# Layer-3 count product: the last source block moves from three bf16 parts to two float32r parts, with new operand tiles in the index buffer's space

A Trainium2 kernel in raw Bass, reviewed for correctness before it was run.

## The reference

~~~python
import numpy as np
import jax
import jax.numpy as jnp
def _softmax(x, axis=-1):
    return jax.nn.softmax(x, axis=axis)
def _gelu(x):
    return jax.nn.gelu(x, approximate=True)
def _silu(x):
    return jax.nn.silu(x)
def _sigmoid(x):
    return jax.nn.sigmoid(x)
def _layernorm(x, axis=-1, eps=1e-05):
    m = jnp.mean(x, axis=axis, keepdims=True)
    v = jnp.var(x, axis=axis, keepdims=True)
    return (x - m) / jnp.sqrt(v + eps)
def _scatter_add(tgt, idx, src, axis=0):
    return tgt.at[idx].add(src)
def _segment_sum(src, seg, n):
    return jax.ops.segment_sum(src, seg, n)
kernel_name = 'mk_gnn_preln_d4_gnn_r8_87c4cf'
def setup_inputs(seed: int=0):
    np.random.seed(seed)
    _w = jnp.asarray
    def _rec_inputs():
        import jax
        import jax.numpy as jnp
        _gk = jax.random.key(seed)
        x = -0.000202 + 1 * jax.random.normal(jax.random.fold_in(_gk, 1), (6250, 128), jnp.float32)
        _s = jax.random.randint(jax.random.fold_in(_gk, 2), (100000,), 0, 6250, jnp.int32)
        _d = jax.random.randint(jax.random.fold_in(_gk, 3), (100000,), 0, 6250, jnp.int32)
        _loop = jnp.arange(6250, dtype=jnp.int32)
        src = jnp.concatenate([_s, _d, _loop])
        dst = jnp.concatenate([_d, _s, _loop])
        _o = jnp.argsort(dst, stable=True)
        src = src[_o]
        dst = dst[_o]
        edge_attr_128 = -6.74381e-05 + 0.999835 * jax.random.normal(jax.random.fold_in(_gk, 13), (206250, 128), jnp.float32)
        edge_attr_2 = -0.000414295 + 0.999828 * jax.random.normal(jax.random.fold_in(_gk, 14), (206250, 2), jnp.float32)
        edge_weight = jax.random.uniform(jax.random.fold_in(_gk, 16), (206250,), jnp.float32, 0.0, 1)
        return (x, src, dst, edge_attr_128, edge_attr_2, edge_weight)
    x, src, dst, edge_attr_128, edge_attr_2, edge_weight = _rec_inputs()
    def _L0_gnn_setup():
        import jax, jax.numpy as jnp
        import numpy as np
        N_NODES = 6250
        key = jax.random.key(seed)
        k1, k2, k3, k4 = jax.random.split(key, 4)
        features = jax.random.normal(k1, (N_NODES, 128), dtype=jnp.float32)
        edge_weight = jax.random.uniform(k2, (100000,), dtype=jnp.float32)
        edge_src = jax.random.randint(k3, (100000,), 0, N_NODES, dtype=jnp.int64)
        edge_dst = jax.random.randint(k4, (100000,), 0, N_NODES, dtype=jnp.int64)
        return {'features': features, 'edge_weight': edge_weight, 'edge_src': edge_src, 'edge_dst': edge_dst}
    _L0_gnn_all = _L0_gnn_setup()
    _L0_gnn_in = {k: v for k, v in _L0_gnn_all.items() if k in ()}
    del _L0_gnn_all
    def _L1_gnn_setup():
        import jax, jax.numpy as jnp
        import numpy as np
        N_NODES = 6250
        N_EDGES = 100000
        IN_DIM = 128
        OUT_DIM = 128
        EDGE_DIM = 2
        LN_EPS = 1e-05
        key = jax.random.key(seed)
        ks = jax.random.split(key, 8)
        s = lambda fan_in: 1.0 / np.sqrt(fan_in)
        x = jax.random.normal(ks[0], (N_NODES, IN_DIM), dtype=jnp.float32)
        edge_attr = jax.random.normal(ks[1], (N_EDGES, EDGE_DIM), dtype=jnp.float32)
        mW1 = jax.random.normal(ks[2], (2 * IN_DIM + EDGE_DIM, OUT_DIM), dtype=jnp.float32) * s(2 * IN_DIM + EDGE_DIM)
        mb1 = jnp.zeros((OUT_DIM,), jnp.float32)
        mW2 = jax.random.normal(ks[3], (OUT_DIM, OUT_DIM), dtype=jnp.float32) * s(OUT_DIM)
        mb2 = jnp.zeros((OUT_DIM,), jnp.float32)
        uW1 = jax.random.normal(ks[4], (IN_DIM + OUT_DIM, OUT_DIM), dtype=jnp.float32) * s(IN_DIM + OUT_DIM)
        ub1 = jnp.zeros((OUT_DIM,), jnp.float32)
        uW2 = jax.random.normal(ks[5], (OUT_DIM, OUT_DIM), dtype=jnp.float32) * s(OUT_DIM)
        ub2 = jnp.zeros((OUT_DIM,), jnp.float32)
        gamma = jnp.ones((OUT_DIM,), jnp.float32)
        beta = jnp.zeros((OUT_DIM,), jnp.float32)
        edge_index = jax.random.randint(ks[6], (2, N_EDGES), 0, N_NODES, dtype=jnp.int64 if jax.config.jax_enable_x64 else jnp.int32)
        return {'x': x, 'edge_attr': edge_attr, 'mW1': mW1, 'mb1': mb1, 'mW2': mW2, 'mb2': mb2, 'uW1': uW1, 'ub1': ub1, 'uW2': uW2, 'ub2': ub2, 'gamma': gamma, 'beta': beta, 'edge_index': edge_index}
    _L1_gnn_all = _L1_gnn_setup()
    _L1_gnn_in = {k: v for k, v in _L1_gnn_all.items() if k in ('mW1', 'mb1', 'mW2', 'mb2', 'uW1', 'ub1', 'uW2', 'ub2', 'gamma', 'beta')}
    del _L1_gnn_all
    def _L2_gnn_setup():
        import jax, jax.numpy as jnp
        import numpy as np
        N_NODES = 6250
        N_EDGES = 100000
        HIDDEN = 128
        key = jax.random.key(seed)
        k1, k2, k3, k4, k5, k6 = jax.random.split(key, 6)
        stdv = 1.0 / np.sqrt(HIDDEN)
        h = jax.random.normal(k1, (N_NODES, HIDDEN), dtype=jnp.float32)
        edge_src = jax.random.randint(k2, (N_EDGES,), 0, N_NODES, dtype=jnp.int32)
        edge_dst = jax.random.randint(k3, (N_EDGES,), 0, N_NODES, dtype=jnp.int32)
        edge_val = jax.random.uniform(k4, (N_EDGES,), dtype=jnp.float32)
        weight = jax.random.uniform(k5, (HIDDEN, HIDDEN), dtype=jnp.float32, minval=-stdv, maxval=stdv)
        bias = jax.random.uniform(k6, (HIDDEN,), dtype=jnp.float32, minval=-stdv, maxval=stdv)
        return {'h': h, 'edge_src': edge_src, 'edge_dst': edge_dst, 'edge_val': edge_val, 'weight': weight, 'bias': bias}
    _L2_gnn_all = _L2_gnn_setup()
    _L2_gnn_in = {k: v for k, v in _L2_gnn_all.items() if k in ('weight', 'bias')}
    del _L2_gnn_all
    def _L3_gnn_setup():
        import jax, jax.numpy as jnp
        import numpy as np
        N = 12500
        E = 78125
        D = 128
        L = 3
        NUM_GRAPHS = 512
        LN_EPS = 1e-05
        def _layernorm(x, g, b):
            mu = jnp.mean(x, axis=-1, keepdims=True)
            var = jnp.mean(jnp.square(x - mu), axis=-1, keepdims=True)
            return (x - mu) * jax.lax.rsqrt(var + LN_EPS) * g + b
        key = jax.random.key(seed)
        ks = jax.random.split(key, 14)
        h = jax.random.normal(ks[0], (N, D), dtype=jnp.float32)
        h_edge_attr = jax.random.normal(ks[1], (E, D), dtype=jnp.float32)
        batch = jnp.sort(jax.random.randint(ks[2], (N,), 0, NUM_GRAPHS))
        edge_index = jax.random.randint(ks[3], (2, E), 0, N)
        s = 0.02
        W1 = jax.random.normal(ks[4], (L, D, D), dtype=jnp.float32) * s
        b1 = jnp.zeros((L, D), dtype=jnp.float32)
        g1 = jnp.ones((L, D), dtype=jnp.float32)
        be1 = jnp.zeros((L, D), dtype=jnp.float32)
        W2 = jax.random.normal(ks[5], (L, D, D), dtype=jnp.float32) * s
        b2 = jnp.zeros((L, D), dtype=jnp.float32)
        g2 = jnp.ones((L, D), dtype=jnp.float32)
        be2 = jnp.zeros((L, D), dtype=jnp.float32)
        return {'h': h, 'h_edge_attr': h_edge_attr, 'batch': batch, 'edge_index': edge_index, 'W1': W1, 'b1': b1, 'g1': g1, 'be1': be1, 'W2': W2, 'b2': b2, 'g2': g2, 'be2': be2}
    _L3_gnn_all = _L3_gnn_setup()
    _L3_gnn_in = {k: v for k, v in _L3_gnn_all.items() if k in ('W1', 'b1', 'g1', 'be1', 'W2', 'b2', 'g2', 'be2')}
    del _L3_gnn_all
    return {'x': x, 'src': src, 'dst': dst, 'edge_attr_128': edge_attr_128, 'edge_attr_2': edge_attr_2, 'edge_weight': edge_weight, 'L1_gnn_mW1': _L1_gnn_in['mW1'], 'L1_gnn_mb1': _L1_gnn_in['mb1'], 'L1_gnn_mW2': _L1_gnn_in['mW2'], 'L1_gnn_mb2': _L1_gnn_in['mb2'], 'L1_gnn_uW1': _L1_gnn_in['uW1'], 'L1_gnn_ub1': _L1_gnn_in['ub1'], 'L1_gnn_uW2': _L1_gnn_in['uW2'], 'L1_gnn_ub2': _L1_gnn_in['ub2'], 'L1_gnn_gamma': _L1_gnn_in['gamma'], 'L1_gnn_beta': _L1_gnn_in['beta'], 'L2_gnn_weight': _L2_gnn_in['weight'], 'L2_gnn_bias': _L2_gnn_in['bias'], 'L3_gnn_W1': _L3_gnn_in['W1'], 'L3_gnn_b1': _L3_gnn_in['b1'], 'L3_gnn_g1': _L3_gnn_in['g1'], 'L3_gnn_be1': _L3_gnn_in['be1'], 'L3_gnn_W2': _L3_gnn_in['W2'], 'L3_gnn_b2': _L3_gnn_in['b2'], 'L3_gnn_g2': _L3_gnn_in['g2'], 'L3_gnn_be2': _L3_gnn_in['be2']}
def reference(x, src, dst, edge_attr_128, edge_attr_2, edge_weight, L1_gnn_mW1, L1_gnn_mb1, L1_gnn_mW2, L1_gnn_mb2, L1_gnn_uW1, L1_gnn_ub1, L1_gnn_uW2, L1_gnn_ub2, L1_gnn_gamma, L1_gnn_beta, L2_gnn_weight, L2_gnn_bias, L3_gnn_W1, L3_gnn_b1, L3_gnn_g1, L3_gnn_be1, L3_gnn_W2, L3_gnn_b2, L3_gnn_g2, L3_gnn_be2):
    import jax
    import jax.numpy as jnp
    def _L0_gnn_ref(features, edge_weight, edge_src, edge_dst):
        import jax, jax.numpy as jnp
        import numpy as np
        N_NODES = 6250
        msgs = edge_weight[:, None] * features[edge_src]
        out = jax.ops.segment_sum(msgs, edge_dst, num_segments=N_NODES)
        return out
    def _L1_gnn_ref(x, edge_attr, mW1, mb1, mW2, mb2, uW1, ub1, uW2, ub2, gamma, beta, edge_index):
        import jax, jax.numpy as jnp
        import numpy as np
        N_NODES = 6250
        N_EDGES = 100000
        IN_DIM = 128
        OUT_DIM = 128
        EDGE_DIM = 2
        LN_EPS = 1e-05
        num_nodes = x.shape[0]
        src, dst = (edge_index[0], edge_index[1])
        msg_in = jnp.concatenate([x[src], x[dst], edge_attr], axis=-1)
        msgs = jnp.maximum(msg_in @ mW1 + mb1, 0.0) @ mW2 + mb2
        agg = jax.ops.segment_sum(msgs, dst, num_segments=num_nodes)
        cnt = jax.ops.segment_sum(jnp.ones((dst.shape[0],), x.dtype), dst, num_segments=num_nodes)
        agg = agg / jnp.clip(cnt, 1.0)[:, None]
        upd_in = jnp.concatenate([x, agg], axis=-1)
        upd = jnp.maximum(upd_in @ uW1 + ub1, 0.0) @ uW2 + ub2
        upd = upd + x
        mu = jnp.mean(upd, axis=-1, keepdims=True)
        var = jnp.mean(jnp.square(upd - mu), axis=-1, keepdims=True)
        return (upd - mu) * jax.lax.rsqrt(var + LN_EPS) * gamma + beta
    def _L2_gnn_ref(h, edge_src, edge_dst, edge_val, weight, bias):
        import jax, jax.numpy as jnp
        import numpy as np
        N_NODES = 6250
        N_EDGES = 100000
        HIDDEN = 128
        support = jnp.matmul(h, weight)
        msgs = edge_val[:, None] * support[edge_src]
        out = jax.ops.segment_sum(msgs, edge_dst, num_segments=N_NODES)
        out = out + bias
        out = jax.nn.relu(out)
        return out
    def _L3_gnn_ref(h, h_edge_attr, batch, edge_index, W1, b1, g1, be1, W2, b2, g2, be2):
        import jax, jax.numpy as jnp
        import numpy as np
        N = 12500
        E = 78125
        D = 128
        L = 3
        NUM_GRAPHS = 512
        LN_EPS = 1e-05
        def _layernorm(x, g, b):
            mu = jnp.mean(x, axis=-1, keepdims=True)
            var = jnp.mean(jnp.square(x - mu), axis=-1, keepdims=True)
            return (x - mu) * jax.lax.rsqrt(var + LN_EPS) * g + b
        src = edge_index[0]
        dst = edge_index[1]
        n = h.shape[0]
        for l in range(W1.shape[0]):
            msg = h[src] + h_edge_attr
            agg = jax.ops.segment_sum(msg, dst, num_segments=n)
            out = agg + h
            z = _layernorm(out @ W1[l].T + b1[l], g1[l], be1[l])
            z = jax.nn.gelu(z, approximate=False)
            z = _layernorm(z @ W2[l].T + b2[l], g2[l], be2[l])
            h = jax.nn.gelu(z + h, approximate=False)
        return h
    edge_index = jnp.stack([src, dst])
    batch0 = jnp.zeros((6250,), jnp.int32)
    h = jnp.maximum(_layernorm(x, axis=-1), 0.0)
    x = x + _L0_gnn_ref(h, edge_weight, src, dst)
    h = jnp.maximum(_layernorm(x, axis=-1), 0.0)
    x = x + _L1_gnn_ref(h, edge_attr_2, L1_gnn_mW1, L1_gnn_mb1, L1_gnn_mW2, L1_gnn_mb2, L1_gnn_uW1, L1_gnn_ub1, L1_gnn_uW2, L1_gnn_ub2, L1_gnn_gamma, L1_gnn_beta, edge_index)
    h = jnp.maximum(_layernorm(x, axis=-1), 0.0)
    x = x + _L2_gnn_ref(h, src, dst, edge_weight, L2_gnn_weight, L2_gnn_bias)
    h = jnp.maximum(_layernorm(x, axis=-1), 0.0)
    x = x + _L3_gnn_ref(h, edge_attr_128, batch0, edge_index, L3_gnn_W1, L3_gnn_b1, L3_gnn_g1, L3_gnn_be1, L3_gnn_W2, L3_gnn_b2, L3_gnn_g2, L3_gnn_be2)
    return x
_drawn_inputs = setup_inputs
def setup_inputs(seed=0):
    import zlib
    import numpy as np
    out = dict(_drawn_inputs(seed))
    spreads = {'L1_gnn_mb1': (0.0, 0.8),
     'L1_gnn_mb2': (0.0, 0.8),
     'L1_gnn_ub1': (0.0, 0.646),
     'L1_gnn_ub2': (0.0, 0.373),
     'L1_gnn_gamma': (1.0, 0.2),
     'L1_gnn_beta': (0.0, 0.416),
     'L3_gnn_b1': (0.0, 0.8),
     'L3_gnn_g1': (1.0, 0.2),
     'L3_gnn_be1': (0.0, 0.752),
     'L3_gnn_b2': (0.0, 0.1),
     'L3_gnn_g2': (1.0, 0.539),
     'L3_gnn_be2': (0.0, 0.48)}
    factors = {'edge_attr_2': 8.0, 'L2_gnn_bias': 8.0}
    for name, (base, spread) in spreads.items():
        noise = np.random.default_rng([zlib.crc32(name.encode()), seed]).standard_normal(out[name].shape)
        drawn = base * np.exp(spread * noise) if base else spread * noise
        out[name] = jnp.asarray(drawn.astype(out[name].dtype))
    for name, factor in factors.items():
        out[name] = (out[name] * factor).astype(out[name].dtype)
    return out
~~~

## The kernel before

This version passed the check below.

Parts that the change does not touch are left out, as marked.

~~~python
from contextlib import ExitStack
import concourse.bass as bass
from concourse import mybir
FP32 = mybir.dt.float32
I32 = mybir.dt.int32
ALU = mybir.AluOpType
ACT = mybir.ActivationFunctionType
ENG = mybir.EngineType
NODES = 6250
EDGES = 206250
F = 128
P = 128
BLOCKS = -(-NODES // P)
LAST = NODES - (BLOCKS - 1) * P
TILES = -(-EDGES // P)
TG = -(-TILES // P)
EROWS = TG * P * P
BSTEPS = 35
STEPS = 1712
ESTEPS = BLOCKS * BSTEPS
SG = -(-STEPS // P)
TROWS = SG * P
U = 16
QUAD = 4
QUADS = U // QUAD
AHEAD = 2 * QUAD
BODIES = STEPS // U
SLOTS = 8
PARTS = 3
KA = 2 * PARTS * PARTS
STAGED = 1 + 4 * BODIES
EPS = 1e-5
FAR = 1 << 20
LAYERS = 3
CHUNK = 4
CHUNKS = BLOCKS // CHUNK
C1 = CHUNKS + 1
WN = 2
WCOLS = WN * BLOCKS
WPB = P // WN
WINDOWS = BLOCKS * WPB
WG = -(-WINDOWS // P)
QW = 4
RING = 4
BANKS = 3
WSLOT = 2 * P
GROUPS = WPB // QW
HW = 8
HOTS = WPB // HW
HSLOTS = 3
WPAD = 4 * -(-WCOLS // 4)
BF16 = mybir.dt.bfloat16
NP = BLOCKS * P
HALF = P // WN
RUN = HALF + 1
SUP = 2 * P
SUPS = EROWS // SUP
WCH = 5
WGC = WG // WCH
SIZES = [QUAD] * (BSTEPS // QUAD) + [BSTEPS % QUAD]
QB = len(SIZES)
QN = BLOCKS * QB
EQ = 3
GATHERS = [sum(SIZES[m % QB] for m in range(n % EQ, n + 1, EQ)) for n in range(QN)]
DONE = [(b + 1) * QB for b in range(BLOCKS)]
BLOCK_DONE = {n: b for b, n in enumerate(DONE)}
EARLY_CHUNKS = 11
LAG = {"counted": 1, "mean": 1, "x_row": 4, "turned": 2, "agg": 3, "agg_turned": 5, "hidden": 6, "out": 7, "t_aggr": 8, "x_new": 10, "x_norm": 12,
       "new_turned": 14, "support": 15}
POSITIONS = QN + LAG["support"] + 4
EWN = 6
SPREAD = [2, 1, 1, 2, 1, 1, 2, 1, 1]
OF_BLOCK = sum(SPREAD)
FIRST_GROUPS = 6
GROUPS_OF, GROUP_POS, GROUPS_AT = [], [], {}
# ... lines 76 to 82 left out
RINGED = [k for k, (_c, _d) in enumerate(GROUPS_OF) if _d < BLOCKS - 1]
SUMS_OF_CHUNK = -(-BLOCKS // CHUNK)
LAST_SRC = EARLY_CHUNKS * CHUNK
FSRC = BLOCKS - LAST_SRC
FWINS = -(-BLOCKS // 2)
FW_FIRST = 7
FW_SLOT = [0, 1, 2, 3, 4, 5, 6, 7, 8, 9, 3, 4, 5, 6, 7, 8, 9, 5, 6, 7, 8, 9, 7, 8, 9]
FW_USE = [FW_SLOT[:w].count(FW_SLOT[w]) for w in range(FWINS)]
FW_BEFORE = [max([v for v in range(w) if FW_SLOT[v] == FW_SLOT[w]], default=None) for w in range(FWINS)]
COUNTS_BEHIND = 4
PARTS_AT = {b * QB - 6: b for b in range(1, BLOCKS)}
ENDS_IN = {(b + 1) * QB - 1: b for b in range(BLOCKS)}
WINDOW_LOADS = {}
# ... lines 96 to 110 left out
NODE_USES = uses("support", "new_turned", "hidden", "agg_turned", "turned")
SUM_USES = uses("out", "agg")
ALL_NODE_USES = len(NODE_USES)
LOOPED = {name: (2 - (1 + lag // QB), FIRST_GROUPS + (EARLY_CHUNKS - 1) * CHUNK - (1 + lag // QB)) for name, lag in LAG.items()}
assert WCH * WGC == WG and BODIES * U == STEPS and CHUNKS * CHUNK + 1 == BLOCKS and CHUNKS % 2 == 0 and EROWS >= EDGES + BSTEPS * P
assert TROWS >= max(ESTEPS, TILES + BLOCKS - 1) and STEPS % U == 0 and STEPS >= TILES + BLOCKS - 1
def build_gnn(nc, x, rec, dst_rows, ends, sup_ends, attr128, attr2, mW1, mb1, mW2, mb2, uW1, ub1, uW2, ub2, gamma, beta,
              W2g, bias2g, L3W1T, L3b1, L3g1, L3be1, L3W2T, L3b2, L3g2, L3be2, out):
    ctx = ExitStack()
    with ctx:
        def sb(name, shape, dt=FP32):
            return ctx.enter_context(nc.sbuf_tensor(name, shape, dt))
        def sem(name):
            return ctx.enter_context(nc.semaphore(name))
        flag_tab = nc.dram_tensor("flag_tab", (1, 1), I32).ap()
        weight_mat = nc.dram_tensor("weight_mat", (BLOCKS, P, NP), FP32).ap()
        count_mat = nc.dram_tensor("count_mat", (BLOCKS, P, NP), BF16).ap()
        step_tab = nc.dram_tensor("step_tab", (2, AHEAD + TROWS), I32).ap()
        body_tab = nc.dram_tensor("body_tab", (2, BODIES + 1, 32), I32).ap()
        blk_row, start_row = body_tab[0], body_tab[1]
        rel_tab = nc.dram_tensor("rel_tab", (1, TROWS * P), BF16).ap()
        at_tab = nc.dram_tensor("at_tab", (TROWS, KA, P), BF16).ap()
        x_tab = nc.dram_tensor("x_tab", (NP, F), FP32).ap()
        tables = [nc.dram_tensor(f"table{k}", (NODES, F), FP32).ap() for k in range(2)]
        X = sb("X", [P, BLOCKS, F])
        H = sb("H", [P, BLOCKS, F])
        ACC = sb("ACC", [P, BLOCKS, 2 * F + 1])
        T1 = sb("T1", [P, BLOCKS, F])
        BIG = sb("BIG", [P, 2 * NP])
        HT = BIG[:, 0:NP]
# ... lines 141 to 149 left out
        assert at == 11280
        G = G_.rearrange("p (s f) -> p s f", f=F)
        HE = HE_.rearrange("p (s f) -> p s f", f=2 * F + 1)
        DT = DT_.rearrange("p (s f) -> p s f", f=QUAD * P)
        D = [D_[:, k * P:(k + 1) * P] for k in range(U)]
        DTB = DT_.bitcast(BF16).rearrange("p (s f) -> p s f", f=QUAD * P)
        RELB = RELB_.bitcast(BF16).rearrange("p (q e) -> p q e", e=QUAD * P)
        A18 = A18_.bitcast(BF16).rearrange("p (q e) -> p q e", e=QUAD * P)
        BODY = sb("BODY", [P, 2, 32], I32)
        SRC = sb("SRC", [P, TROWS + U], mybir.dt.uint16)
        REL_WT = sb("REL_WT", [P, 2 * NP // 4])
        REL = REL_WT[:, 0:TROWS // 2].bitcast(BF16)
        WT = REL_WT[:, TROWS // 2:TROWS // 2 + TROWS]
        IDX = sb("IDX", [P, 3, U], I32)
        QUAD_IDX = IDX[:, 0, :].rearrange("p (q u) -> p q u", u=QUAD)
        ACCB = ACC[:, :, 0:PARTS * F // 2].bitcast(BF16)
        STEP_IDX = D_[:, EQ * QUAD * P:EQ * QUAD * P + 3 * BSTEPS].bitcast(I32).rearrange("p (k s) -> p k s", s=BSTEPS)
        BODYf = BODY[:, :, :].rearrange("p k s -> p (k s)")
        T1f = T1[:, :, :].rearrange("p b f -> p (b f)")
        ACCf = ACC[:, :, :].rearrange("p b f -> p (b f)")
        LO = T1f[:, 0:WINDOWS // 2].bitcast(BF16)
        CODE = T1f[:, WINDOWS // 2:WINDOWS].bitcast(BF16)
        WW = BIG[:, 2 * NP - WINDOWS:2 * NP]
        TD = ACCf[:, 0:WG * SUP]
        RB = ACCf[:, 0:WG * WN * RUN * 3].rearrange("p (g j c r) -> p g j c r", j=WN, c=RUN, r=3)
        TJ = BIG[:, 0:WGC * SUPS].rearrange("p (k c) -> p k c", c=SUPS)
        DLBI = BIG[:, WGC * SUPS:(WGC + 1) * SUPS].bitcast(I32)
        DLB = BIG[:, (WGC + 1) * SUPS:(WGC + 2) * SUPS]
        LOF = BIG[:, 0:WG * P].rearrange("p (g j c) -> p g j c", j=WN, c=HALF)
        CODEF = BIG[:, WG * P:2 * WG * P].rearrange("p (g j c) -> p g j c", j=WN, c=HALF)
        WF = T1f[:, NP - WG * P:NP].rearrange("p (g j c) -> p g j c", j=WN, c=HALF)
        HOT = (1 + PARTS) * HW * WPAD // 2
# ... lines 182 to 185 left out
        OA_ = T1f[:, WINDOWS + HOT:WINDOWS + HOT + HSLOTS * HW * P // 2]
        assert WINDOWS + HOT + HSLOTS * HW * P // 2 <= NP
        OA = OA_.bitcast(BF16).rearrange("p (s w c) -> p s w c", s=HSLOTS, w=HW)
        OH = [flat.bitcast(BF16).rearrange("p (k w c) -> p k w c", k=1 + PARTS, w=HW) for flat in (OH0_, OH1_, WT[:, 0:HOT])]
        WST = WST_.bitcast(BF16).rearrange("p (a k w j) -> p a k w j", a=2, k=2 + PARTS, w=WPB)
        RELH0 = WG * WN * RUN * 3
        RELH = ACCf[:, RELH0:RELH0 + TROWS // 2].bitcast(BF16).rearrange("p (g c) -> p g c", c=P)
        AT = T1f[:, NP - SG * 2 * P:NP]
        ATv = AT.rearrange("p (g e c) -> p g e c", e=P, c=2)
        PT = BIG[:, 2 * NP - SG * PARTS * P:2 * NP].bitcast(BF16).rearrange("p (g k e) -> p g k e", k=2 * PARTS, e=P)
        WB = [ACCf[:, k * NP:(k + 1) * NP] for k in range(2)]
        CB = [HT.bitcast(BF16)[:, k * NP:(k + 1) * NP] for k in range(2)]
        WIN = [BIG[:, (1 - k) * NP:(2 - k) * NP] for k in range(2)]
        def of_parts(flat):
            return flat[:, 0:3 * NP // 2].bitcast(BF16).rearrange("p (b k f) -> p b k f", k=3, f=F)
        HP = [of_parts(BIG), of_parts(ACCf)]
        CIN = [REL_WT[:, 0:NP // 2].bitcast(BF16), BIG[:, 3 * NP // 2:2 * NP].bitcast(BF16), ACCf[:, 3 * NP // 2:2 * NP].bitcast(BF16)]
        NODE = sb("NODE", [P, 12, F])
        NB_O, NB_OT, NB_Z, NB_ZT, NB_Y, NB_S = ([NODE[:, 2 * k + par, :] for par in range(2)] for k in range(6))
        OLD_T, NEW_T, MEAN_B, OLD_B, MEAN_T, AGG_B = (NODE[:, k, :] for k in (0, 1, 2, 3, 10, 11))
        X_ROW = [NODE[:, 4 + par, :] for par in range(2)]
        HIDDEN_T, NEW_B = (D_[:, EQ * QUAD * P + (k + 2) * P - 16:EQ * QUAD * P + (k + 3) * P - 16] for k in range(2))
        EW = [WT[:, k * CHUNK * P:(k + 1) * CHUNK * P] for k in range(3)]
        EW += [BIG[:, 11280 + k * CHUNK * P:11280 + (k + 1) * CHUNK * P] for k in range(2)]
        EW += [NODE[:, 6:6 + CHUNK, :].rearrange("p k f -> p (k f)")]
        LAST_EW = REL_WT[:, TROWS // 2 + 3 * CHUNK * P:TROWS // 2 + 4 * CHUNK * P]
        assert len(EW) == EWN and TROWS // 2 + 4 * CHUNK * P <= 2 * NP // 4
        FW = [BIG[:, w * 2 * FSRC * P:(w + 1) * 2 * FSRC * P] for w in range(FW_FIRST)]
        FW += [BIG[:, 3 * NP // 2 + w * 2 * FSRC * P:3 * NP // 2 + (w + 1) * 2 * FSRC * P] for w in range(2)]
        FW += [NODE[:, 0:2 * FSRC, :].rearrange("p k f -> p (k f)")]
        REST = SRC[:, 0:2 * F].bitcast(FP32)
        NODEf = NODE[:, :, :].rearrange("p k f -> p (k f)")
        taken = [0]
        def early(n, dt=FP32):
            at, taken[0] = taken[0], taken[0] + n
            assert taken[0] <= 12 * F
            return NODEf[:, at:at + n].bitcast(dt) if dt != FP32 else NODEf[:, at:at + n]
        ident = sb("ident", [P, P])
        iota = sb("iota", [P, P])
        iotai = T1[:, 1, :].bitcast(I32)
        ones = sb("ones", [P, P])
# ... lines 227 to 256 left out
        WS = early(2 * WPB).rearrange("p (k w) -> p k w", w=WPB)
# ... lines 258 to 279 left out
        ST = sb("ST", [P, BLOCKS, 6])
        MV = sb("MV", [P, BLOCKS, 2])
# ... lines 282 to 285 left out
        RS = BIG[:, 2 * NP - SG * 3 * P:2 * NP].rearrange("p (g c r) -> p g c r", c=P, r=3)
        RELF = BIG[:, 0:SG * P].rearrange("p (g c) -> p g c", c=P)
        SRCF = BIG[:, SG * P:2 * SG * P].rearrange("p (g c) -> p g c", c=P)
        cmp = T2[:, 2 * SG * P:2 * SG * P + SG * (BLOCKS - 1)].rearrange("p (g b) -> p g b", b=BLOCKS - 1)
        assert 2 * SG * P + SG * (BLOCKS - 1) <= NP
        PP = [ctx.enter_context(nc.psum_tensor(f"ps{k}", [P, 1024], FP32)) for k in range(4)]
        PS = [PP[k // 2][:, k % 2 * 512:(k % 2 + 1) * 512] for k in range(8)]
# ... lines 293 to 350 left out
        t_std, xr_used = sem("t_std_ready"), sem("x_row_used")
        xn_aggr, xn_std, xn_norm, newh = sem("new_x_mean_var_ready"), sem("new_x_std_ready"), sem("new_x_scale_ready"), sem("new_h_ready")
        counts_ready, node_step, t_aggr = general_sum, general_hot, general_staged
        (q_high, q_rest, q_mid, q_parts), (block_out, group_added), PASSED = (sT_sb, agg_sb, aT_sb, o_sb), (sup_sb, u_sb), 1
        quad_summed, (group_summed, GROUPS0) = sum_ready, (general_slots, SLOTS)
        (edges_ready, EDGES_READY), (edges_ps, EDGES_PS) = (cmp_ready, TG + 1), (tau_ready, 2)
        means_ready, node_ps, node_free, dsum_ps, dsum_free = s_ready, sT_ps, aT_ps, u_ps, sup_ps
        xrow_in = [agg_ps, o_ps]
        ew_in = general_gathered[0:EWN]
        (last_ew_in, LAST_EW0) = (x_in, 32)
        fw_edge = [None] * 4 + [len(RINGED) - EWN + j for j in range(EWN)]
        fw_in = [general_out, general_gathered[EWN], general_gathered[EWN + 1], general_init] + [ew_in[k % EWN] for k in fw_edge[4:]]
        fw_base = [0] * 4 + [16 * (k // EWN + 1) for k in fw_edge[4:]]
        gathered, GATHERED0 = chunk_in[0:QUADS], 16 * WGC * (WN + 1)
        attr_in = [sem(f"attr_in{k}") for k in range(QUADS)]
        copied = (hT_sb, p_sb, q_sb, sT_sb, agg_sb, aT_sb, u_sb, o_sb, sup_sb)
        def chunks(eng, body):
            with eng.Fori(0, CHUNKS // 2) as i:
                body(i * 2, CHUNK, 0)
# ... lines 370 to 386 left out
        def due(n, name, body):
            b = BLOCK_DONE.get(n - LAG[name])
            if b is not None:
                body(b)
        def wait_alone(eng, signal, value):
            eng.wait_ge(signal, value)
            eng.sem_inc(waits_passed, 1)
        def node_store(eng, dram, array, signal):
            eng.dma_start(dram[0:(BLOCKS - 1) * P, :].rearrange("(b p) f -> p b f", p=P),
                          array[:, 0:BLOCKS - 1, :]).then_inc(signal, 16)
            eng.dma_start(dram[(BLOCKS - 1) * P:NODES, :], array[0:LAST, BLOCKS - 1, :]).then_inc(signal, 16)
        def registers(engine, row, i, top, lag=0, n=U):
            _, values = nc.values_load_multi_w_load_instructions(
# ... lines 400 to 429 left out
        def same_buffer(l, v):
            if not isinstance(v, int) or v >= 2:
                return l * BLOCKS + (v - 1)
            return l * BLOCKS - v if l else None
        def reused(eng, signal, l, v):
            if same_buffer(l, v) is not None:
                eng.wait_ge(signal, same_buffer(l, v))
        def sizes():
            return [(c, CHUNK if c < CHUNKS else 1, c % 2) for c in range(C1)]
        UPDATE_SLOTS = C1 + 9
# ... lines 440 to 451 left out
        HT_PS = counts(C1, ("old", 0), ("new", 8))
        HT_SB = counts(C1 + 1, ("old", 0), ("new", 8))
        ROWS = counts(0, ("mean", 0), ("h", 1), ("x", 3), ("bias", 8))
        AGGR = counts(12, ("x", 6), ("t", 4))
        STD = counts(2, ("t", 5), ("x", 7), ("t_normed", 5))
        NORM = counts(2, ("t", 5), ("x", 7))
# ... lines 458 to 461 left out
        EARLY = NP // (CHUNK * 3 * F // 2)
# ... lines 463 to 477 left out
        ONE = 2 * F
        TABLE_PIECES = 5
        WCOPIES = 3 * -(-WG // 4)
        block = ctx.enter_context(nc.Block())
        @block.sync
        def _(sp):
# ... lines 484 to 524 left out
            def load_counts():
                def load(l, b, k):
                    sp.dma_start(CIN[k], count_mat[b, :, :]).then_inc(cblk_in[k], 16)
                sp.wait_ge(fin_ps, FIN0 + BLOCKS)
                load(0, 1, 1)
# ... lines 530 to 532 left out
                for l in range(LAYERS):
                    if l:
                        sp.wait_ge(csum_ps, l * BLOCKS)
                        load(l, 2, 0)
                        sp.wait_ge(csum_ps, l * BLOCKS + 2)
                        load(l, 3, 1)
                    with sp.Fori(2 if l else 1, BLOCKS // 2) as i:
                        for par in range(2):
                            sp.wait_ge(csum_ps, l * BLOCKS + (i * 2 + par - 1))
                            load(l, i * 2 + par, par)
                    sp.wait_ge(csum_ps, l * BLOCKS + BLOCKS - 2)
                    load(l, BLOCKS - 1, 0)
                    if l + 1 < LAYERS:
# ... lines 546 to 548 left out
                        load(l + 1, 0, 2)
                        sp.wait_ge(csum_ps, l * BLOCKS + BLOCKS - 1)
                        load(l + 1, 1, 1)
            def general_table(array, signal, count):
                wait_alone(sp, signal, count)
                node_store(sp, tables[0], array, general_out)
            sp.wait_ge(h_ready, C1)
# ... lines 556 to 566 left out
            sp.wait_ge(acc_ready, 3)
            def attr_rows(i, q, first):
                sp.wait_ge(slots_free, i * U + (q + 1) * QUAD)
                for u in range(q * QUAD, (q + 1) * QUAD):
# ... lines 571 to 607 left out
            def edge_loads():
# ... lines 609 to 611 left out
                for n in range(POSITIONS):
# ... lines 613 to 621 left out
                    if n == 2 * QB:
                        sp.wait_ge(q_sb, C1 + 1)
                        layer_loads(0)
                sp.wait_ge(quad_summed, QN)
                for w in range(FW_FIRST + 1):
                    final_window(w)
# ... lines 628 to 631 left out
                final_window(FW_FIRST + 2)
                sp.dma_start(CIN[0], count_mat[0, :, :]).then_inc(cblk_in[0], 16)
                for w in range(FW_FIRST + 3, FWINS):
                    sp.wait_ge(fin_ps, FIN0 + 2 * FW_BEFORE[w] + 2)
# ... lines 636 to 661 left out
        def _(pool):
# ... lines 663 to 696 left out
            def staged_block(b, par, i):
# ... lines 698 to 704 left out
                wait_alone(pool, part_staged, b * 5 + 1)
                pool.tensor_tensor(WS[:, 0, :], WW[:, at], first(2), ALU.subtract).then_inc(part_staged, 1)
                wait_alone(pool, part_staged, b * 5 + 2)
                pool.tensor_copy(WST[:, par, 3, :, :], over4(WS[:, 0, :])).then_inc(part_staged, 1)
                wait_alone(pool, part_staged, b * 5 + 3)
                pool.tensor_tensor(WS[:, 1, :], WS[:, 0, :], first(3), ALU.subtract).then_inc(part_staged, 1)
                wait_alone(pool, part_staged, b * 5 + 4)
                pool.tensor_copy(WST[:, par, 4, :, :], over4(WS[:, 1, :])).then_inc(part_staged, 1)
# ... lines 713 to 743 left out
            def edge_gathers():
                for n in range(QN):
# ... lines 746 to 748 left out
                    if n >= EQ:
                        pool.wait_ge(rows_added, n - EQ + 1)
                    for u in range(SIZES[r]):
                        pool.indirect_dma_start(G[:, q * QUAD + u, :], None, tables[1],
# ... lines 753 to 784 left out
                general(1)
            two_ways(pool, overfull, edge_gathers, general_way)
            def next_parts():
                pool.wait_ge(fin_ps, FIN0 + BLOCKS)
                for c in range(C1):
                    nb = CHUNK if c < CHUNKS else 1
                    pool.tensor_copy(blk(T1, c, nb), ACC[:, c * CHUNK:c * CHUNK + nb, F:2 * F]).then_inc(attr_moved, 1)
                pool.wait_ge(attr_moved, C1)
                pool.wait_ge(parts_ready, C1)
                for l in range(LAYERS - 1):
                    to = HP[(l + 1) % 2]
                    with pool.Fori(0, BLOCKS) as v:
                        step = l * BLOCKS * 3 + v * 3
                        wait_alone(pool, gelu_done, l * BLOCKS + (v + 1))
                        pool.tensor_copy(to[:, v, 0, :], H[:, v, :]).then_inc(rest_step, 1)
                        wait_alone(pool, rest_step, step + 1)
                        pool.tensor_tensor(REST, H[:, v, :], to[:, v, 0, :], ALU.subtract).then_inc(rest_step, 1)
                        wait_alone(pool, rest_step, step + 2)
                        pool.tensor_copy(to[:, v, 1, :], REST).then_inc(rest_step, 1)
                        wait_alone(pool, rest_step, step + 3)
                        pool.tensor_tensor(to[:, v, 2, :], REST, to[:, v, 1, :], ALU.subtract).then_inc(parts_ready, 1)
            def general_gathers():
                for l in range(LAYERS):
                    general(l + 2)
            two_ways(pool, overfull, next_parts, general_gathers)
            with pool.Fori(0, BLOCKS) as v:
                wait_alone(pool, gelu_done, (LAYERS - 1) * BLOCKS + (v + 1))
                pool.tensor_tensor(X[:, v, :], X[:, v, :], H[:, v, :], ALU.add).then_inc(out_ready, 1)
        @block.scalar
        def _(act):
            for s in copied:
# ... lines 816 to 820 left out
            def relu_norm(n):
# ... lines 822 to 827 left out
                chunks(act, body)
            def copy_out(ready, done, to, pair, func=ACT.Copy, base=0, as_blocks=False, **kw):
                def body(c, nb, par):
                    act.wait_ge(ready, base + c + 1)
# ... lines 832 to 901 left out
            def attr_rows(i, q):
                first = registers(ENG.Activation, start_row, i, EROWS - P, -q * QUAD, QUAD)
                act.wait_ge(slots_free, i * U + (q + 1) * QUAD)
                for u in range(QUAD):
                    act.dma_start(HE[:, q * QUAD + u, F:2 * F], attr128[bass.ds(first[u], P), :]).then_inc(attr_in[q], 16)
            def load_edges(n):
                r, q = n % QB, n % EQ
# ... lines 909 to 912 left out
            def dense_quad(n):
                r, q = n % QB, n % EQ
                act.wait_ge(rows_added, n + 1)
                if r == 0 and 1 <= n // QB < BLOCKS - 2:
                    stage_block(n // QB + 2)
# ... lines 918 to 926 left out
            def act_quad(i, q, more):
                act.wait_ge(rows_added, i * QUADS + (q + 1))
                if more:
                    stage(i * U + (q + QUADS) * QUAD, q)
# ... lines 931 to 1092 left out
        def _(pe):
# ... lines 1094 to 1163 left out
            def turn(ready, offset, ps, sb_, array, pair, base=0):
# ... lines 1165 to 1170 left out
                chunks_of_pe(body)
            def times(ready, offset, ps, sb_, arrayT, weights, pair, base=0, bias=None):
                def body(c, nb, par):
                    pe.wait_ge(ready, c + offset)
                    pe.wait_ge(sb_, base + c)
                    for j in range(nb):
# ... lines 1177 to 1208 left out
            def edge_rows(i, q, b, again_):
                pe.wait_ge(dt_ready, i * QUADS + (q + 1))
                pe.wait_ge(a18_in[q], (i + 1) * 16)
                if again_:
                    pe.wait_ge(rows_added, i * QUADS + (q - 1))
                for u in range(QUAD):
                    to = PS[q % 2][:, u * F:(u + 1) * F]
# ... lines 1216 to 1218 left out
            def hidden_ready(i, q):
                pe.wait_ge(relu_done, i * QUADS + (q + 1))
                pe.wait_ge(onehot_ready, i * QUADS + (q + 1))
                pe.wait_ge(attr_in[q % QUADS], (i + q // QUADS + 1) * 16 * QUAD)
            def edge_sum(step, k, u):
# ... lines 1224 to 1232 left out
            def turn_old_h(c, nb):
                pe.wait_ge(hT_sb, HT_SB["old", c - 1] if c else C1 + 1)
                for j in range(nb):
                    mm = pe.transpose(PS[0][:, j * P:(j + 1) * P], H[:, c * CHUNK + j, :], ident[:, :])
# ... lines 1237 to 1255 left out
            def update(c, nb):
# ... lines 1257 to 1259 left out
                pe.matmul(PS[4][:, 0:nb * P], uW1s[:, 0, :], cols(HT, c, nb), start=True, stop=False)
                pe.matmul(PS[4][:, 0:nb * P], uW1s[:, 1, :], cols(T2, c, nb), start=False, stop=True).then_inc(u_ps, 1)
            def times_u2(c, nb):
                pe.wait_ge(u_sb, c + 2)
# ... lines 1264 to 1267 left out
            def turn_new_h(c, nb):
                pe.wait_ge(h_ready, 2 * C1 + c + 1)
                pe.wait_ge(hT_sb, HT_SB["new", c - 1] if c else HT_SB["old", 0])
                for j in range(nb):
                    mm = pe.transpose(PS[6][:, j * P:(j + 1) * P], H[:, c * CHUNK + j, :], ident[:, :])
# ... lines 1273 to 1315 left out
            def block_hidden(b, par):
                pe.wait_ge(node_free, node_use("agg_turned", b))
                pe.wait_ge(node_free, node_use("hidden", b) - 1)
                pe.matmul(PS[2][:, 0:P], uW1s[:, 0, :], OLD_T, start=True, stop=False)
                pe.matmul(PS[2][:, 0:P], uW1s[:, 1, :], T1[:, b, :], start=False, stop=True).then_inc(node_ps, 1)
            def block_upd(b, par):
                pe.wait_ge(node_free, node_use("hidden", b))
# ... lines 1323 to 1350 left out
            def dense_rows(b, r, par):
# ... lines 1352 to 1354 left out
                if not isinstance(b, int) or b or r >= 2:
                    pe.wait_ge(rows_added, b * QB + (r - 1))
                if r == 0:
                    pe.wait_ge(q_parts, b + (PASSED + 1))
# ... lines 1359 to 1364 left out
            def dense_sums(b, r, par):
                q = r % EQ
                pe.wait_ge(relu_done, b * QB + (r + 1))
                pe.wait_ge(onehot_ready, b * QB + (r + 1))
                pe.wait_ge(attr_in[q], b * (16 * QB // EQ) + 16 * (r // EQ + 1))
                if r == 0 and (not isinstance(b, int) or b >= 2):
                    pe.wait_ge(block_out, b + (PASSED - 1))
                for u in range(SIZES[r]):
                    mm = pe.matmul(PS[4 + par][:, 0:2 * F + 1], D[q * QUAD + u], HE[:, q * QUAD + u, :],
                                   start=(r == 0 and u == 0), stop=(r == QB - 1 and u == SIZES[r] - 1))
                mm.then_inc(quad_summed, 1)
            def count_products(l, par, k, first, last):
                for h in range(first, last):
                    mm = pe.matmul(PS[par][:, 0:3 * F], CIN[k][:, h * P:(h + 1) * P], HP[l % 2][:, h, :, :].rearrange("p k f -> p (k f)"),
                                   start=(h == 0), stop=(h == BLOCKS - 1))
                if last == BLOCKS:
                    mm.then_inc(csum_ps, 1)
            def final_products():
                pe.wait_ge(node_free, ALL_NODE_USES)
                pe.wait_ge(block_out, PASSED + BLOCKS)
                pe.wait_ge(group_added, PASSED + EARLY_CHUNKS * SUMS_OF_CHUNK)
                for d in range(BLOCKS):
                    c, w = d // CHUNK, d // 2
                    if d % 2 == 0:
                        pe.wait_ge(fw_in[FW_SLOT[w]], fw_base[FW_SLOT[w]] + 16 * (FW_USE[w] + 1))
                    if d % CHUNK == 0 and c >= 2:
# ... lines 1391 to 1395 left out
                    if (d % CHUNK == CHUNK - 1 or d == BLOCKS - 1) and c >= COUNTS_BEHIND:
                        if c == COUNTS_BEHIND:
                            pe.wait_ge(cblk_in[0], 16)
                        pe.wait_ge(parts_ready, c - COUNTS_BEHIND + 1)
                        count_products(0, 0, 0, (c - COUNTS_BEHIND) * CHUNK, (c - COUNTS_BEHIND + 1) * CHUNK)
# ... lines 1401 to 1454 left out
                    pe.matmul(PS[6 + par][:, 0:F], NB_ZT[par], L_W2[l], start=True, stop=True).then_inc(y_ps, 1)
                return ((1, turn_sum), (2, times_w1), (3, turn_z), (4, times_w2))
            def node_products(l, b):
                for lag, body in stages(l):
                    if 0 <= b - lag < BLOCKS:
                        body(b - lag, (b - lag) % 2)
            def products(l, b, par, nth):
                pe.wait_ge(cblk_in[par], (l * (BLOCKS // 2) + nth) * 16)
                reused(pe, osum_ready, l, b)
                count_products(l, par, par, 0, BLOCKS)
            def first_layer_start():
                pe.wait_ge(fin_free, FIN0 + C1)
                for c in range(C1 - COUNTS_BEHIND, C1):
                    pe.wait_ge(parts_ready, c + 1)
                    count_products(0, 0, 0, c * CHUNK, min((c + 1) * CHUNK, BLOCKS))
                products(0, 1, 1, 1)
                node_products(0, 1)
            def next_layer_start(l):
                known, lead = C1 + (l - 1) * BLOCKS, 44
                pe.wait_ge(cblk_in[1], (l * (BLOCKS // 2) + 1) * 16)
                reused(pe, osum_ready, l, 1)
                for n, (first, last) in enumerate(((0, 15), (15, 30), (30, lead))):
                    pe.wait_ge(parts_ready, known + last)
                    count_products(l, 1, 1, first, last)
                    node_products(l - 1, BLOCKS + n)
                pe.wait_ge(cblk_in[2], l * 16)
                reused(pe, osum_ready, l, 0)
                count_products(l, 0, 2, 0, 15)
                node_products(l - 1, BLOCKS + 3)
                count_products(l, 0, 2, 15, lead)
                pe.wait_ge(parts_ready, known + BLOCKS)
                count_products(l, 0, 2, lead, BLOCKS)
                count_products(l, 1, 1, lead, BLOCKS)
                node_products(l, 1)
            def dense_layers():
                for l in range(LAYERS):
                    pe.wait_ge(layer_in, LAYERS * 128 if l else 128)
                    if l:
                        next_layer_start(l)
                    else:
                        first_layer_start()
                    for b in range(2, 6):
# ... lines 1497 to 1514 left out
        def _(dve):
# ... lines 1516 to 1526 left out
            def statistics(array, n, wait=None, base=None):
# ... lines 1528 to 1536 left out
                for k, step in enumerate(steps):
                    step().then_inc(aggr_done, 1)
                    dve.wait_ge(aggr_done, ((n - 1) * len(steps) if base is None else base) + (k + 1))
            def rstds(n, std):
                dve.wait_ge(std_ready, std)
# ... lines 1542 to 1617 left out
            for g in range(SG):
                dve.wait_ge(rows_gathered, 16 * SG)
                dve.tensor_copy(SRCF[:, g, :], RS[:, g, :, 0].bitcast(I32)).then_inc(rel_ready, 1)
                dve.tensor_scalar(RELF[:, g, :], RS[:, g, :, 1].bitcast(I32), b128[:, g:g + 1], None, ALU.subtract).then_inc(rel_ready, 1)
            dve.wait_ge(weights_in, 16 * 20)
            for j in range(PARTS):
# ... lines 1624 to 1641 left out
            def attr_rest(k):
                dve.wait_ge(at_high, 2 * (k + 1))
                for c in range(2):
                    to = PT[:, :, c * PARTS + PARTS - 1, :] if k else ATv[:, :, :, c]
                    dve.tensor_tensor(to, ATv[:, :, :, c], PT[:, :, c * PARTS + k, :], ALU.subtract).then_inc(at_rest, 1)
            held_edges(0, 0)
            held_edges(0, 1)
# ... lines 1649 to 1882 left out
            def q_rest1(b):
                dve.wait_ge(q_high, PASSED + b + 1)
                dve.tensor_tensor(T1[:, b, :], T1[:, b, :], ACCB[:, b, 0:F], ALU.subtract).then_inc(q_rest, 1)
            def q_part3(b):
                dve.wait_ge(q_mid, PASSED + b + 1)
                dve.tensor_tensor(ACCB[:, b, 2 * F:3 * F], T1[:, b, :], ACCB[:, b, F:2 * F], ALU.subtract).then_inc(q_parts, 1)
            def dense_turned(n):
                r, q = n % QB, n % EQ
# ... lines 1891 to 1895 left out
            def dense_rows_plus(n):
# ... lines 1897 to 1900 left out
                if n >= EQ:
                    dve.wait_ge(quad_summed, n - EQ + 1)
                dve.tensor_tensor(HE[:, steps, 0:F], PS[n % 2][:, 0:size * F].rearrange("p (u f) -> p u f", f=F), G[:, steps, :], ALU.add).then_inc(rows_added, 1)
            def dense_onehots(n):
                r, q = n % QB, n % EQ
# ... lines 1906 to 1908 left out
                dve.tensor_tensor(D_[:, q * QUAD * P:(q * QUAD + size) * P].rearrange("p (u d) -> p u d", d=P),
                                  iota[:, :].rearrange("p (a d) -> p a d", a=1).broadcast_to([P, size, P]),
                                  REL[:, step:step + size].rearrange("p (u a) -> p u a", a=1).broadcast_to([P, size, P]), ALU.is_equal).then_inc(onehot_ready, 1)
            def sums_out(b):
                dve.tensor_copy(ACC[:, b, :], PS[4 + b % 2][:, 0:2 * F + 1]).then_inc(block_out, 1)
# ... lines 1914 to 1960 left out
            def final_chunks():
# ... lines 1962 to 1978 left out
                def rest(c, nb):
                    own = slice(c * CHUNK, c * CHUNK + nb)
                    dve.wait_ge(part1, c + 1)
                    dve.tensor_tensor(ACC[:, own, 0:F], blk(H, c, nb), HP[0][:, own, 0, :], ALU.subtract).then_inc(part2, 1)
                def third_part(c, nb):
                    own = slice(c * CHUNK, c * CHUNK + nb)
                    dve.wait_ge(part3, c + 1)
                    dve.tensor_tensor(HP[0][:, own, 2, :], ACC[:, own, 0:F], HP[0][:, own, 1, :], ALU.subtract).then_inc(parts_ready, 1)
                for t in range(C1 + 3):
                    slot(t, 0, final_x)
# ... lines 1989 to 2018 left out
            two_ways(dve, overfull, edge_way, general_way)
            def stages(l, out_sum):
                done = lambda v: l * BLOCKS + (v + 1)
                def stats_z(v, par, _):
# ... lines 2023 to 2040 left out
                def norm_z(v, par, _):
                    dve.wait_ge(z_std, done(v))
                    dve.reciprocal(rstd[:, par:par + 1], rstd[:, par:par + 1]).then_inc(z_rstd, 1)
                    dve.wait_ge(z_rstd, done(v))
                    dve.tensor_scalar(NB_Z[par], NB_Z[par], MV[:, par, 0:1], rstd[:, par:par + 1], ALU.subtract, ALU.mult).then_inc(zn_ready, 1)
                def norm_y(v, par, _):
                    dve.wait_ge(y_std, done(v))
                    dve.reciprocal(rstd[:, 2 + par:3 + par], rstd[:, 2 + par:3 + par]).then_inc(y_rstd, 1)
                    dve.wait_ge(y_rstd, done(v))
                    dve.tensor_scalar(NB_Y[par], NB_Y[par], MV[:, 2 + par, 0:1], rstd[:, 2 + par:3 + par], ALU.subtract, ALU.mult).then_inc(y_normed, 1)
                    dve.wait_ge(y_normed, done(v))
                    dve.tensor_tensor(NB_Y[par], NB_Y[par], L_G2[l], ALU.mult).then_inc(y_scaled, 1)
                    dve.wait_ge(y_scaled, done(v))
                    dve.wait_ge(h_shifted, done(v))
                    dve.tensor_tensor(NB_Y[par], NB_Y[par], NB_S[par], ALU.add).then_inc(yn_ready, 1)
                staggered(dve, ((0, out_sum), (2, stats_z), (4, stats_y), (4, shift_h), (2, norm_z), (4, norm_y)))
            def dense_layers():
                dve.wait_ge(attr_moved, C1)
                for l in range(LAYERS):
                    dve.wait_ge(layer_in, LAYERS * 128 if l else 128)
                    def out_sum(v, par, _):
                        reused(dve, oT_ps, l, v)
                        dve.tensor_tensor(NB_O[par], H[:, v, :], T1[:, v, :], ALU.add).then_inc(csum_part, 1)
                        dve.wait_ge(csum_ps, l * BLOCKS + (v + 1))
                        for n, k in enumerate((2, 1, 0)):
                            dve.wait_ge(csum_part, (l * BLOCKS + v) * 3 + (n + 1))
                            dve.tensor_tensor(NB_O[par], NB_O[par], PS[par][:, k * F:(k + 1) * F], ALU.add).then_inc(osum_ready if k == 0 else csum_part, 1)
                    if l:
                        dve.wait_ge(gelu_done, l * BLOCKS)
                    stages(l, out_sum)
# ... lines 2071 to 2086 left out
_INS = ["x", "rec", "dst_rows", "ends", "sup_ends", "edge_attr_128", "edge_attr_2", "L1_gnn_mW1", "L1_gnn_mb1", "L1_gnn_mW2", "L1_gnn_mb2",
        "L1_gnn_uW1", "L1_gnn_ub1", "L1_gnn_uW2", "L1_gnn_ub2", "L1_gnn_gamma", "L1_gnn_beta", "L2_gnn_weight", "L2_gnn_bias",
        "L3_gnn_W1", "L3_gnn_b1", "L3_gnn_g1", "L3_gnn_be1", "L3_gnn_W2", "L3_gnn_b2", "L3_gnn_g2", "L3_gnn_be2"]
def kernel(**inputs):
# ... lines 2091 to 2110 left out
    for name in _INS:
# ... lines 2112 to 2114 left out
        args.append(nc.dram_tensor(f"in_{name}", a.shape, mybir.dt.from_np(a.dtype), kind="ExternalInput").ap())
    out = nc.dram_tensor("out", (NODES, F), FP32, kind="ExternalOutput").ap()
# ... lines 2117 to 2120 left out
~~~

## The change

The neighbour sum of each dense layer is a product of integer edge counts with H split into three bf16 parts. The change takes the last of the 49 source blocks out of that form and multiplies it as float32r. VectorE widens the exact counts into `COUNTS_R`, GpSimd splits H into a rounded high part and a remainder in `H_R`, and one 256-column matmul closes the accumulation group. The new tiles lie in the tail of `SRC`, which is idle by then, and the finished edge phase's semaphores `rows_added` and `onehot_ready` are counted on from `QN`.

~~~diff
--- before.py
+++ after.py
@@ -49,8 +49,9 @@
 HOTS = WPB // HW
 HSLOTS = 3
 WPAD = 4 * -(-WCOLS // 4)
 BF16 = mybir.dt.bfloat16
+FP32R = mybir.dt.float32r
 NP = BLOCKS * P
 HALF = P // WN
 RUN = HALF + 1
 SUP = 2 * P
@@ -155,8 +156,9 @@
         DTB = DT_.bitcast(BF16).rearrange("p (s f) -> p s f", f=QUAD * P)
         RELB = RELB_.bitcast(BF16).rearrange("p (q e) -> p q e", e=QUAD * P)
         A18 = A18_.bitcast(BF16).rearrange("p (q e) -> p q e", e=QUAD * P)
         BODY = sb("BODY", [P, 2, 32], I32)
+        src_at = nc.sbuf_base
         SRC = sb("SRC", [P, TROWS + U], mybir.dt.uint16)
         REL_WT = sb("REL_WT", [P, 2 * NP // 4])
         REL = REL_WT[:, 0:TROWS // 2].bitcast(BF16)
         WT = REL_WT[:, TROWS // 2:TROWS // 2 + TROWS]
@@ -213,8 +215,10 @@
         FW = [BIG[:, w * 2 * FSRC * P:(w + 1) * 2 * FSRC * P] for w in range(FW_FIRST)]
         FW += [BIG[:, 3 * NP // 2 + w * 2 * FSRC * P:3 * NP // 2 + (w + 1) * 2 * FSRC * P] for w in range(2)]
         FW += [NODE[:, 0:2 * FSRC, :].rearrange("p k f -> p (k f)")]
         REST = SRC[:, 0:2 * F].bitcast(FP32)
+        COUNTS_R = [nc.alloc_sbuf_tensor_at(f"COUNTS_R{k}", [P, P], FP32R, offset=src_at + 4 * F + k * 4 * P) for k in range(2)]
+        H_R = [nc.alloc_sbuf_tensor_at(f"H_R{k}", [P, 2 * F], FP32R, offset=src_at + 4 * F + 8 * P + k * 8 * F) for k in range(2)]
         NODEf = NODE[:, :, :].rearrange("p k f -> p (k f)")
         taken = [0]
         def early(n, dt=FP32):
             at, taken[0] = taken[0], taken[0] + n
@@ -356,8 +360,9 @@
         (edges_ready, EDGES_READY), (edges_ps, EDGES_PS) = (cmp_ready, TG + 1), (tau_ready, 2)
         means_ready, node_ps, node_free, dsum_ps, dsum_free = s_ready, sT_ps, aT_ps, u_ps, sup_ps
         xrow_in = [agg_ps, o_ps]
         ew_in = general_gathered[0:EWN]
+        (counts_r, COUNTS_R0), (h_r, H_R0) = (rows_added, QN), (onehot_ready, QN)
         (last_ew_in, LAST_EW0) = (x_in, 32)
         fw_edge = [None] * 4 + [len(RINGED) - EWN + j for j in range(EWN)]
         fw_in = [general_out, general_gathered[EWN], general_gathered[EWN + 1], general_init] + [ew_in[k % EWN] for k in fw_edge[4:]]
         fw_base = [0] * 4 + [16 * (k // EWN + 1) for k in fw_edge[4:]]
@@ -790,8 +795,13 @@
                     nb = CHUNK if c < CHUNKS else 1
                     pool.tensor_copy(blk(T1, c, nb), ACC[:, c * CHUNK:c * CHUNK + nb, F:2 * F]).then_inc(attr_moved, 1)
                 pool.wait_ge(attr_moved, C1)
                 pool.wait_ge(parts_ready, C1)
+                def last_parts(l):
+                    pool.tensor_copy(H_R[l % 2][:, 0:F], H[:, BLOCKS - 1, :]).then_inc(h_r, 1)
+                    pool.wait_ge(h_r, H_R0 + 2 * l + 1)
+                    pool.tensor_tensor(H_R[l % 2][:, F:2 * F], H[:, BLOCKS - 1, :], H_R[l % 2][:, 0:F], ALU.subtract).then_inc(h_r, 1)
+                last_parts(0)
                 for l in range(LAYERS - 1):
                     to = HP[(l + 1) % 2]
                     with pool.Fori(0, BLOCKS) as v:
                         step = l * BLOCKS * 3 + v * 3
@@ -802,8 +812,9 @@
                         wait_alone(pool, rest_step, step + 2)
                         pool.tensor_copy(to[:, v, 1, :], REST).then_inc(rest_step, 1)
                         wait_alone(pool, rest_step, step + 3)
                         pool.tensor_tensor(to[:, v, 2, :], REST, to[:, v, 1, :], ALU.subtract).then_inc(parts_ready, 1)
+                    last_parts(l + 1)
             def general_gathers():
                 for l in range(LAYERS):
                     general(l + 2)
             two_ways(pool, overfull, next_parts, general_gathers)
@@ -1372,14 +1383,16 @@
                 for u in range(SIZES[r]):
                     mm = pe.matmul(PS[4 + par][:, 0:2 * F + 1], D[q * QUAD + u], HE[:, q * QUAD + u, :],
                                    start=(r == 0 and u == 0), stop=(r == QB - 1 and u == SIZES[r] - 1))
                 mm.then_inc(quad_summed, 1)
-            def count_products(l, par, k, first, last):
-                for h in range(first, last):
+            def count_products(l, par, k, first, last, nth=0):
+                for h in range(first, min(last, BLOCKS - 1)):
                     mm = pe.matmul(PS[par][:, 0:3 * F], CIN[k][:, h * P:(h + 1) * P], HP[l % 2][:, h, :, :].rearrange("p k f -> p (k f)"),
-                                   start=(h == 0), stop=(h == BLOCKS - 1))
+                                   start=(h == 0), stop=False)
                 if last == BLOCKS:
-                    mm.then_inc(csum_ps, 1)
+                    pe.wait_ge(counts_r, l * BLOCKS + nth + (COUNTS_R0 + 1))
+                    pe.wait_ge(h_r, H_R0 + 2 * (l + 1))
+                    pe.matmul(PS[par][:, 0:2 * F], COUNTS_R[par][:, :], H_R[l % 2][:, :], start=False, stop=True).then_inc(csum_ps, 1)
             def final_products():
                 pe.wait_ge(node_free, ALL_NODE_USES)
                 pe.wait_ge(block_out, PASSED + BLOCKS)
                 pe.wait_ge(group_added, PASSED + EARLY_CHUNKS * SUMS_OF_CHUNK)
@@ -1460,9 +1473,9 @@
                         body(b - lag, (b - lag) % 2)
             def products(l, b, par, nth):
                 pe.wait_ge(cblk_in[par], (l * (BLOCKS // 2) + nth) * 16)
                 reused(pe, osum_ready, l, b)
-                count_products(l, par, par, 0, BLOCKS)
+                count_products(l, par, par, 0, BLOCKS, b)
             def first_layer_start():
                 pe.wait_ge(fin_free, FIN0 + C1)
                 for c in range(C1 - COUNTS_BEHIND, C1):
                     pe.wait_ge(parts_ready, c + 1)
@@ -1482,10 +1495,10 @@
                 count_products(l, 0, 2, 0, 15)
                 node_products(l - 1, BLOCKS + 3)
                 count_products(l, 0, 2, 15, lead)
                 pe.wait_ge(parts_ready, known + BLOCKS)
-                count_products(l, 0, 2, lead, BLOCKS)
-                count_products(l, 1, 1, lead, BLOCKS)
+                count_products(l, 0, 2, lead, BLOCKS, 0)
+                count_products(l, 1, 1, lead, BLOCKS, 1)
                 node_products(l, 1)
             def dense_layers():
                 for l in range(LAYERS):
                     pe.wait_ge(layer_in, LAYERS * 128 if l else 128)
@@ -2057,9 +2070,20 @@
             def dense_layers():
                 dve.wait_ge(attr_moved, C1)
                 for l in range(LAYERS):
                     dve.wait_ge(layer_in, LAYERS * 128 if l else 128)
-                    def out_sum(v, par, _):
+                    def counts_exact(v, par, k, signal, value):
+                        dve.wait_ge(signal, value)
+                        dve.tensor_copy(COUNTS_R[par][:, :], CIN[k][:, (BLOCKS - 1) * P:BLOCKS * P]).then_inc(counts_r, 1)
+                    if l:
+                        counts_exact(0, 0, 2, cblk_in[2], l * 16)
+                        counts_exact(1, 1, 1, cblk_in[1], (l * (BLOCKS // 2) + 1) * 16)
+                    else:
+                        counts_exact(0, 0, 0, cblk_in[0], 16)
+                    def out_sum(v, par, half):
+                        if not isinstance(v, int) or (v or not l) and v < BLOCKS - 1:
+                            dve.wait_ge(csum_ps, l * BLOCKS + (v + 1))
+                            counts_exact(v + 1, 1 - par, 1 - par, cblk_in[1 - par], (l * (BLOCKS // 2) + half + (1 + par)) * 16)
                         reused(dve, oT_ps, l, v)
                         dve.tensor_tensor(NB_O[par], H[:, v, :], T1[:, v, :], ALU.add).then_inc(csum_part, 1)
                         dve.wait_ge(csum_ps, l * BLOCKS + (v + 1))
                         for n, k in enumerate((2, 1, 0)):
~~~

## The check

The check is the build for the chip, then a run in the instruction-level simulator with its race detector on. The run must end, and the outputs must be finite and agree with the reference within bounds. The ways it can end:

A. it passes
B. a data race: two accesses to the same memory (SBUF, PSUM or DRAM) that nothing orders, a PSUM bank conflict among them
C. a semaphore race: a wait that different increments can meet, or an increment or clear that is not ordered with a wait and can change what the wait sees
D. deadlock or hang: instructions wait on each other for ever, whether the build finds the cycle, the simulator stops, or the run times out
E. NaN or inf turns up in an output or on the way
F. wrong values: finite, but they differ from the reference by more than the check allows
G. a read of memory that was never written or still holds another tile's data, or an access out of bounds
H. the build refuses the kernel: no space, an operand or instruction that the hardware rules do not allow, or a check of the builder such as low-precision accumulation
I. the chip stops the program with an error

## The review, before the run

Space. `SRC` holds TROWS + U = 1808 uint16, or 3616 bytes. `REST` takes bytes 0–511, `COUNTS_R` 512–1535 and `H_R` 1536–3583. Everything fits with 32 bytes to spare, provided `nc.sbuf_base` is the address `SRC` then gets. `BODY` (256 bytes) and `BIG` are multiples of 32 bytes, so padding is unlikely. The last index reads of `SRC` precede the gathers, which precede the final products and `parts_ready`.

COUNTS_R. VectorE writes and PE reads.
- Layer 0 converts block 0, then v+1 for v = 0..47, giving 49 increments. Later layers convert blocks 0 and 1, then v+1 for v = 1..47, again 49. PE waits for `l * BLOCKS + nth + (COUNTS_R0 + 1)`, which matches.
- Reuse: block v+1 overwrites the tile of block v-1 only after `csum_ps` reaches block v. Across layers, VectorE has already waited for block 48's sum.

CIN is now read by VectorE too. The sync engine reloads a buffer only after that block's `csum_ps`. PE's closing matmul raises it after waiting on `counts_r`, so the new read is ordered transitively.

Load counts. Buffer 0 gets 25 loads in layer 0 and 24 per later layer; buffer 1 gets 24 per layer. Block b needs `l*24 + b//2 + 1`. With half = v//2, `half + (1 + par)` gives v//2+1 for even v and v//2+2 for odd v, both right. Block 48 of layer 1 needs 49, which is 24+23+2. This relies on the unseen `staggered` passing v//2 and giving v = 48 as a Python integer. The paired loops elsewhere end at 47.

H_R. GpSimd raises `h_r` twice per layer: its own wait is `H_R0 + 2*l + 1`, PE's is `H_R0 + 2*(l+1)`. The first call follows `parts_ready` = C1, so H is final. Later calls follow `gelu_done` of block 48. Block 48 of H is rewritten only by work downstream of PE's `h_r` wait. `H_R[0]` is reused in layer 2, long after layer 0's products.

Semaphores. Edge-phase increments total QN = 49·9 = 441 on each. GpSimd's new increments follow `fin_ps` and `parts_ready`, hence all earlier increments and waits. The general path is a separate branch.

Deadlock. PE's closing matmul for b needs VectorE to enter `out_sum(b-1)`. The next thing PE does, `turn_sum(b-1)`, already needed all of that sum. Only `csum_ps(b)` lies between, and only `out_sum(b)` and later loads use it. At a layer start, blocks 0 and 1 are converted before VectorE's `gelu_done` wait. PE issues `node_products(l - 1, BLOCKS + 3)` before either close, so VectorE can drain the old layer.

Shapes and PSUM. `first_layer_start` ends with first = 48, so its bf16 loop is empty and `mm` is not used. The float32r output is columns 0..255, opened by bf16 matmuls with `start` at h = 0, so it accumulates. Columns 256..383 receive no stop flag. The Trainium skill's PSUM page says `last_mm` has no observable effect and that a synchronised partial read is allowed. Only a stricter group check in the tool would object.

Numerics. Counts are small integers, exact after widening. High part plus remainder leaves an error far below bf16 scale for one block of 49. Columns 0 and 1 of the parts are still summed with the third. Rows 106..127 of the last block were already read by the old split, so they are initialised.

Dtypes. Both matmul operands are declared float32r and written by instructions with float32r output, which is the form a rounding check would want. GpSimd writing and reading float32r is unconfirmed by the visible code.

Least trusted: float32r legality on GpSimd together with the narrower closing matmul; after that, the third argument of `staggered`.

A 0.71, B 0.04, C 0.03, D 0.05, E 0.01, F 0.04, G 0.03, H 0.08, I 0.01
Forecast: A.

## The result

The version passed the check. It also gave the right result on a Trainium2 chip.

## Which parts matter

Each of these was run through the same check:

- the change without its part at lines 1486 to 2061 (from `count_products(l, 0, 2, lead, BLOCKS)`) of the kernel before: deadlocked ("DeadlockException: Deadlock detected! / simulate(): machine quiescent with 8 timeline(s) still parked — deadlock: /   core 0 I-11819: parked on SemWait { wait: SyncWait { sync_type: semaphore, id: 185, ant_name: Some("layer_out_ready"), wait_mode: sem_ge_reg, wait_value: None, wait_reg: Some("Pool_tmp_11816") }, receive_overhead_ns: 8 }")

## Why

The change adds operand tiles that other engines must fill before PE may close a PSUM group. It therefore stands or falls on counts.

**`counts_r`.** VectorE fills `COUNTS_R` and PE waits with `pe.wait_ge(counts_r, l * BLOCKS + nth + (COUNTS_R0 + 1))`.
- The edge phase leaves `rows_added` at QN = 49·9 = 441.
- Layer 0 converts block 0 up front, then block v+1 for v = 0..47, which is 49 conversions.
- Later layers convert blocks 0 and 1 up front. The test `(v or not l) and v < BLOCKS - 1` then skips v = 0 and v = 48, so 2 + 47 = 49 again.
- The values of `nth` fit every closing call: the default 0 for block 0 in `first_layer_start`, 0 and 1 in `next_layer_start`, and `b` in `products`.

Leaving out the `1` in `next_layer_start` would let block 1's closing matmul pass on block 0's increment, while `COUNTS_R[1]` may still be in the writing (not run on its own).

**The run with a part left out.** It dropped those two arguments together with all of VectorE's conversions.
- In code order PE comes first to `pe.wait_ge(counts_r, ...)`, which stands before the closing matmul of layer 0's block 0. Without the part nothing visible takes the semaphore past 441, so PE stops there.
- VectorE then stands at `dve.wait_ge(csum_ps, l * BLOCKS + (v + 1))` for v = 0, which in the printed lines only PE's closing matmul raises.
- GpSimd has passed `last_parts(0)` and stands in its loop at `wait_alone(pool, gelu_done, l * BLOCKS + (v + 1))`. It needs the first layer's output, behind VectorE.

The message shows one parked timeline of eight, a `Pool_tmp` wait on "layer_out_ready". That fits `gelu_done`, though the line naming that semaphore is left out. The run proves that the conversions are needed. It does not test their order or the `nth` values separately.

**Source of the conversion.** Block v+1 lies in `CIN[1 - par]`, and VectorE waits for `(l * (BLOCKS // 2) + half + (1 + par)) * 16`. Buffer 0 receives 25 loads in layer 0 and 24 in each later layer; buffer 1 receives 24 per layer. For odd v, block v+1 needs load v//2 + 2 of the layer's count, and the `par` term supplies the extra one, if `half` is v//2 (`staggered`, which passes it, is left out). Without it VectorE could read a buffer one load too early (not run). A buffer is reloaded only behind `csum_ps`, which PE raises after waiting for the conversion.

**Reuse of `COUNTS_R`.** Block v+1 overwrites the tile of block v-1 only after `csum_ps` has counted block v. At a layer's start VectorE has already waited for block 48's sum.

**`H_R`.** GpSimd raises `h_r` twice per layer, and PE waits for `H_R0 + 2 * (l + 1)`. The remainder waits for the high part with `pool.wait_ge(h_r, H_R0 + 2 * l + 1)`. `last_parts(l + 1)` stands after the loop whose last trip waited for block 48, so H is final. Handing `onehot_ready` from VectorE to GpSimd is safe because `fin_ps` and `parts_ready` come first.

**PSUM group.** The bf16 matmul at h = 0 opens 384 columns, and the float32r matmul adds to the first 256 with `start=False`. Columns 256 to 383 get no stop flag. The Trainium skill's PSUM page says that flag has no observable effect on hardware, and the check accepted it.

**Not settled.** How much accuracy float32r keeps, how near the result lies to the bounds, and whether the change saves time are not shown.

## On a chip

A simulator pass by itself leaves open whether the chip rounds the float32r operands as the simulator does, and whether real timing exposes an ordering that the simulated run never met. Here the kernel also gave the right result on a Trainium2 chip, by the stated result. Speed and the behaviour on other inputs rest on nothing shown.

## The review in hindsight

The forecast was right. The deciding step was the count of `counts_r` increments (49 per layer, by two different routes) against PE's wait, joined to the argument that VectorE can reach the next conversion without the sum that PE is waiting to close. The run with the conversions left out deadlocked, which fits PE's dependence on them; it does not test the counts themselves.

Its load arithmetic, `half + (1 + par)` against 25 and 24 loads, was worked with real numbers and holds for half = v//2, which the review named as an assumption. It also noticed that the last call of the loop in `first_layer_start` has an empty bf16 loop, so that `mm` is not used there.

One step was thinner than the rest: "PE waits for `l * BLOCKS + nth + (COUNTS_R0 + 1)`, which matches" was stated without listing the callers. The callers are visible: the default 0 in `first_layer_start`, 0 and 1 in `next_layer_start`, `b` in `products`. Listing them would have closed it.

The two places it trusted least, float32r on GpSimd with the narrower closing matmul and the third argument of `staggered`, could not be closed from the printed lines. The pass closed them, and naming them as open was correct.

## What to carry to other kernels

When a consumer gains a wait on a semaphore carried on from an earlier phase, count the old total, then the new increments per layer along each route, and list every caller that feeds the wait's value. In the run without the conversions the kernel deadlocked; by the code, the consumer's wait was never met. When a group is closed by a matmul narrower than the one that opened it, check that it accumulates with no new start: the skill's PSUM page says that the opening flag clears bits over the whole bank on each quadrant the matmul writes, while the closing flag has no observable effect.
